# A change to a kernel

A Trainium2 kernel in raw Bass for eight cores. Each change is traced through the code before it is run; then its result is given, and at the end why.

## The inputs

From the reference program:

~~~python
kernel_name = 'mk_adaln_ffn_d1_seqx_r8_1b8680'
~~~

The reference program's inputs, by name, type and shape, before any split over the cores:

~~~text
x: float32 [128, 32, 512]
itok_B_0_23: int32 [128]
L0_cond_W: float32 [512, 512]
L0_cond_b: float32 [512]
L0_cond_lora_As: float32 [32, 512, 16]
L0_cond_lora_Bs: float32 [32, 16, 512]
L0_ffn_qweight_gu: uint32 [64, 2752]
L0_ffn_qzeros_gu: uint32 [4, 344]
L0_ffn_scales_gu: float32 [4, 2752]
L0_ffn_g_idx_gu: int32 [512]
L0_ffn_qweight_down: uint32 [172, 512]
L0_ffn_qzeros_down: uint32 [10, 64]
L0_ffn_scales_down: float32 [10, 512]
L0_ffn_g_idx_down: int32 [1376]
~~~

## The kernel

This version passes the check below. Parts that the changes do not touch are left out, as marked.

~~~python
from contextlib import ExitStack
import concourse.bass as bass
import numpy as np
from concourse import mybir
F32 = mybir.dt.float32
F32R = mybir.dt.float32r
BF16 = mybir.dt.bfloat16
I32 = mybir.dt.int32
U32 = mybir.dt.uint32
U16 = mybir.dt.uint16
U8 = mybir.dt.uint8
ALU = mybir.AluOpType
ACT = mybir.ActivationFunctionType
AX_X = mybir.AxisListType.X
CORES = 8
P = 128
D = 512
KT = D // P
F = 1376
FT = -(-F // P)
BATCHES, T = 128, 32
TOKENS = BATCHES * T // CORES
CORE_BATCHES = BATCHES // CORES
SLOTS, R = 32, 16
LB = P // R
LG = CORE_BATCHES // LB
LN = LB * T
LORA_SCALE = 2.0
NIBBLES = 8
BYTES = NIBBLES // 2
TILE_WORDS = P // NIBBLES
GU_GROUPS = D // P
D_GROUPS = F // P
GU_WORDS = F // NIBBLES
D_WORDS = D // NIBBLES
GU_BYTES = 2 * KT * F
Z_WORDS = 2 * GU_GROUPS * TILE_WORDS
LOW_NIBBLES = 0x0F0F0F0F
# ... lines 39 to 51 stand in the diff
INTS = I_SHIFT + 2
C_ONES = 0
C_BIAS = C_ONES + 2
# ... lines 55 to 59 left out
COLUMNS = C_MASK + LB
R_GU = FT * 2 * (GU_GROUPS - 1)
R_D = KT * (D_GROUPS - 1)
RATIOS = R_GU + R_D
# ... lines 64 to 74 stand in the diff
        def sb(name, shape, dt=F32):
            return ctx.enter_context(nc.sbuf_tensor(name, shape, dt))
        def sem(name):
            return ctx.enter_context(nc.semaphore(name))
        x_in = sb("x_in", [P, KT, TOKENS])
        x_hi = sb("x_hi", [P, KT, TOKENS], F32R)
        x_lo = sb("x_lo", [P, KT, TOKENS], F32R)
        wc_in = sb("wc_in", [P, KT, D])
        wc_hi = sb("wc_hi", [P, KT, D], F32R)
        wc_lo = sb("wc_lo", [P, KT, D], F32R)
# ... lines 85 to 98 stand in the diff
        zw_d = sb("zw_d", [P, FT, D_WORDS], U32)
        z_gu_sb = sb("z_gu_sb", [P, 2 * GU_GROUPS * F // 4], U32)
        z_d_sb = sb("z_d_sb", [P, FT, D // 4], U32)
        gu_sum = sb("gu_sum", [P, SUM_SLOTS, 2 * KT * P // 2], U16)
# ... lines 103 to 106 left out
        h_in = sb("h_in", [P, 2, TOKENS])
        columns_sb = sb("columns_sb", [P, COLUMNS])
        inverse = sb("inverse", [P, N_GU + N_D])
        ratios = sb("ratios", [P, RATIOS])
        squares = sb("squares", [P, RATIOS])
# ... lines 112 to 117 stand in the diff
        rows = sb("rows", [P, LG], U32)
        group = sb("group", [P, N_GROUPS])
        group_wrap = sb("group_wrap", [P, N_GROUPS])
        group_rows = sb("group_rows", [P, N_GROUPS], U32)
        scale_rows = sb("scale_rows", [P, KT], U32)
        odd = sb("odd", [P, 1])
        odd_rows_i = sb("odd_rows_i", [1, 1], I32)
        warm = sb("warm", [P, 1])
        h_hi, h_lo = x_hi, x_lo
        warm_operand = gu_sum[:, 0, :].bitcast(BF16)
        rank_mask = columns_sb[:, C_MASK:]
        zw_by_group = zw_gu[:].rearrange("p (g w) -> p g w", g=GU_GROUPS)
        z_by_group = z_gu_sb[:].rearrange("p (g w) -> p g w", g=GU_GROUPS)
        ones = columns_sb[:, C_ONES:C_ONES + 2]
        bias_col = columns_sb[:, C_BIAS:C_BIAS + KT]
# ... lines 133 to 138 left out
        wf = wc_in[:].rearrange("p k n -> p (k n)")
        general_w, general_s = wf[:, 0:2 * KT * P], wf[:, 2 * KT * P:]
# ... lines 141 to 153 stand in the diff
        rows_made, odd_made, odd_filled, odd_taken = (sem("rows_made"), sem("odd_made"), sem("odd_filled"),
                                                      sem("odd_taken"))
# ... lines 156 to 165 stand in the diff
        gu_filled = [sem(f"gu_filled{b}") for b in range(KT)]
        gu_passed = [sem(f"gu_passed{b}") for b in range(KT)]
        down_filled = [sem(f"down_filled{j}") for j in range(KT)]
        down_passed = [sem(f"down_passed{j}") for j in range(KT)]
        h_hi_made, h_lo_made = sem("h_hi_made"), sem("h_lo_made")
        last_h_hi_made, last_h_lo_made = sem("last_h_hi_made"), sem("last_h_lo_made")
        out_made, out_stored = sem("out_made"), sem("out_stored")
        group_rows_made, zeros_gathered = sem("group_rows_made"), sem("zeros_gathered")
        scale_rows_made, scales_gathered = sem("scale_rows_made"), sem("scales_gathered")
        w_scaled, w_hi_made, w_lo_made = sem("w_scaled"), sem("w_hi_made"), sem("w_lo_made")
        general_filled, general_gated, general_h_made = (sem("general_filled"), sem("general_gated"),
                                                         sem("general_h_made"))
        dw_scaled, dw_hi_made, dw_lo_made = sem("dw_scaled"), sem("dw_hi_made"), sem("dw_lo_made")
        general_done = sem("general_done")
# ... lines 180 to 186 left out
        def gu_bank(m, half):
            return m % 2 * 2 + half
        def gu_turn(m, g):
            return m // 2 * GU_GROUPS + g
        def gu_words(m):
# ... lines 192 to 197 stand in the diff
        def general_z_of(m, dt):
            words = slice(m * 2 * P // 4, (m * P + width(m)) * 2 // 4)
# ... lines 200 to 202 left out
        def _(sp):
            def load_q_gu(i, tiles):
                words = slice(gu_words(tiles.start).start, gu_words(tiles.stop - 1).stop)
# ... lines 206 to 215 stand in the diff
                    rows = slice(part * P // 2, (part + 1) * P // 2)
                    sp.dma_start(q_d_sb[rows, tiles.start:tiles.stop, :].rearrange("p m n -> p (m n)"), q_d[:, words]
                                 ).then_inc(q_d_loaded[i], 16)
            def load_q_d_tail():
                n = width(FT - 1) // 2
                for part in range(2):
                    sp.dma_start(q_d_sb[part * n:(part + 1) * n, FT - 1, :], q_d_tail).then_inc(q_d_loaded[2], 16)
# ... lines 223 to 236 stand in the diff
                sp.wait_ge(out_made, i + 1)
                sp.dma_start(outT[j * P:(j + 1) * P, :], x_in[:, j, :]).then_inc(out_stored, 16)
            sp.wait_ge(out_stored, 16 * KT)
        @block.gpsimd
        def _(pool):
# ... lines 242 to 245 left out
            def make_ratios():
# ... lines 247 to 256 left out
                pool.tensor_tensor(squares[:], ratios[:], ratios[:], ALU.mult).then_inc(squares_made, 1)
            def gate_up_weights(m):
                n = 2 * KT * width(m)
                if m >= GU_SLOTS:
                    old = m - GU_SLOTS
                    pool.wait_ge(gu_filled[gu_bank(old, 1)], gu_turn(old, GU_GROUPS))
                pool.wait_ge(gu_summed, m + 1)
                pool.tensor_scalar(gu_w[:, m % GU_SLOTS, 0:n], gu_sum[:, m % SUM_SLOTS, 0:n // 2].bitcast(U8),
                                   1.0, BIAS, ALU.mult, ALU.add).then_inc(gu_made, 1)
# ... lines 266 to 272 stand in the diff
            pool.wait_ge(rows_made, 1)
            for g in range(LG):
                gather(a_rows[:, g, :], lora_a, rows[:, g:g + 1], a_loaded[g])
# ... lines 276 to 296 stand in the diff
                        gather(zw_by_group[:, k, :], z_gu_rows, group_rows[:, k:k + 1], zeros_gathered)
                    for m in range(FT):
# ... lines 299 to 305 left out
                               scales_gathered)
                        h_low(m, 0)
# ... lines 308 to 314 stand in the diff
                act.dma_start(wc_in[:, k, :], wcT[k * P:(k + 1) * P, :]).then_inc(wc_loaded[k], 16)
            act.wait_ge(warm_step, 1)
            act.activation(warm[:], warm[:], ACT.Silu).then_inc(warm_step, 1)
            def x_high(k):
                act.wait_ge(x_loaded[k], 16)
                act.activation(x_hi[:, k, :], x_in[:, k, :], ACT.Copy).then_inc(x_hi_made, 1)
# ... lines 321 to 348 stand in the diff
                    act.activation(gu_ps[0:n, bank, :], gu_ps[0:n, bank, :], ACT.Copy,
                                   scale=r_gu[0:n, m, 0, g:g + 1]).then_inc(gu_passed[bank], 1)
                def silu(m):
                    n, bank = width(m), gu_bank(m, 0)
                    act.wait_ge(gu_filled[bank], gu_turn(m, GU_GROUPS))
                    if m >= 2:
# ... lines 355 to 394 stand in the diff
                        act.activation(gu_w[:, 0, 0:2 * KT * n], general_w[:, 0:2 * KT * n], ACT.Copy
                                       ).then_inc(w_hi_made, 1)
                        act.wait_ge(general_filled, 2 * m + 1)
                        act.activation(gate[0:n, 0], gu_ps[0:n, 0, :], ACT.Silu).then_inc(general_gated, 1)
                        act.wait_ge(dw_scaled, m + 1)
                        act.activation(d_w[0:n, 0, :], general_d[0:n, :], ACT.Copy).then_inc(dw_hi_made, 1)
                        act.wait_ge(general_h_made, m + 1)
                        act.activation(h_hi[0:n, m % H_SLOTS], h_in[0:n, 0], ACT.Copy).then_inc(h_hi_made, 1)
            in_both_forms(act, form)
        @block.vector
        def _(dve):
            steps = [0]
            def settle(instruction):
                steps[0] += 1
                instruction.then_inc(dve_step, 1)
                dve.wait_ge(dve_step, steps[0])
            def x_low(k):
                dve.wait_ge(x_hi_made, k + 1)
                dve.tensor_tensor(x_lo[:, k, :], x_in[:, k, :], x_hi[:, k, :].bitcast(F32),
                                  ALU.subtract).then_inc(x_lo_made, 1)
            def w_low(k):
# ... lines 416 to 434 stand in the diff
                settle(dve.tensor_tensor(group[:], groups, group_wrap[:], ALU.add))
                settle(dve.scalar_tensor_tensor(group[:], group[:], 0.0, ints_sb[:, I_LAST:I_LAST + N_GROUPS],
                                                ALU.max, ALU.min))
                dve.tensor_tensor(unequal[:, 0:N_GROUPS], group[:], ints_sb[:, I_EXPECT:I_EXPECT + N_GROUPS],
                                  ALU.not_equal)
            def invert_scales():
                dve.wait_ge(columns_loaded, 16)
                dve.reciprocal(inverse[:], columns_sb[:, C_GU:C_MASK]).then_inc(inverse_made, 1)
            def count_odd():
# ... lines 444 to 446 left out
                dve.reduce_sum(odd[:], unequal[:], axis=AX_X).then_inc(odd_made, 1)
            def flip(words):
                settle(dve.tensor_scalar(words, words, ALL_BITS, None, ALU.bitwise_xor))
            def unpack_low(apart, packed):
                dve.tensor_scalar(apart[:, 0], packed, LOW_NIBBLES, None, ALU.bitwise_and)
            def unpack_high(apart, packed):
                return dve.tensor_scalar(apart[:, 1], packed, 4, LOW_NIBBLES, ALU.logical_shift_right,
                                         ALU.bitwise_and)
            def gate_up_zeros(tiles):
                of = width(tiles.start) // NIBBLES
                words = slice(tiles.start * Z_WORDS, tiles.start * Z_WORDS + len(tiles) * 2 * GU_GROUPS * of)
                return (z_gu_sb[:, 2 * words.start:2 * words.stop].rearrange("p (t h c) -> p h t c", h=2, c=of),
                        zw_gu[:, words].rearrange("p (t c) -> p t c", c=of))
            def general_gate_up_zeros(g, of, words):
# ... lines 461 to 471 stand in the diff
                settle(dve.tensor_scalar(words, words, shift_main, LOW_NIBBLES, ALU.logical_shift_right,
                                         ALU.bitwise_and))
            def unpack_down(m):
                n = width(m)
                dve.wait_ge(q_d_loaded[0 if m < EARLY else 1 if m < FT - 1 else 2], 32)
# ... lines 477 to 479 left out
            def sum_gate_up(m):
                n = KT * width(m)
                unpack_gate_up(m)
                if m >= SUM_SLOTS:
                    dve.wait_ge(gu_made, m - SUM_SLOTS + 1)
                dve.tensor_tensor(gu_sum[:, m % SUM_SLOTS, 0:n].rearrange("p (g n) -> p g n", g=GU_GROUPS),
                                  q_of(m, U16), z_of(m, U16), ALU.add).then_inc(gu_summed, 1)
            def sum_down(m):
                n = width(m)
                unpack_down(m)
                if m >= SUM_SLOTS:
                    dve.wait_ge(d_made, m - SUM_SLOTS + 1)
                dve.tensor_tensor(d_sum[0:n, m % SUM_SLOTS], q_d_sb[0:n, m].bitcast(U16),
                                  z_d_sb[0:n, group_of(m)].bitcast(U16), ALU.add).then_inc(d_summed, 1)
            dve.memset(warm_operand, 0.0).then_inc(warm_zeros, 1)
            def ranks_masked(g):
                tokens = slice(g * LN, (g + 1) * LN)
                dve.wait_ge(ranks_filled, g + 1)
                dve.tensor_tensor(ranks[:, tokens].rearrange("p (b t) -> p b t", t=T),
# ... lines 499 to 546 stand in the diff
                    dve.tensor_scalar(gu_ps[0:n, bank, :], gu_ps[0:n, bank, :], r_gu[0:n, m, 1, g:g + 1], None,
                                      ALU.mult).then_inc(gu_passed[bank], 1)
                def inner(m):
                    n, bank = width(m), gu_bank(m, 1)
                    dve.wait_ge(gu_filled[bank], gu_turn(m, GU_GROUPS))
                    dve.wait_ge(gu_passed[gu_bank(m, 0)], gu_turn(m, GU_GROUPS))
                    if m >= 2:
                        dve.wait_ge(h_lo_made, m - 1)
                    dve.scalar_tensor_tensor(h_in[0:n, m % 2], gu_ps[0:n, bank, :],
                                             s_gu[0:n, m, 1, GU_GROUPS - 1:GU_GROUPS], gate[0:n, m % 2],
                                             ALU.mult, ALU.mult).then_inc(gu_passed[bank], 1)
                def pass_down(m, j):
# ... lines 559 to 604 stand in the diff
                                      h_hi[0:n, m % H_SLOTS].bitcast(F32), ALU.subtract
                                      ).then_inc(last_h_lo_made, 1)
                    for j in OUT_ORDER:
                        dve.wait_ge(down_filled[j], FT)
# ... lines 609 to 616 stand in the diff
                    flip(zw_d[:])
                    full = slice(0, (FT - 1) * 2 * TILE_WORDS)
                    rest = slice(full.stop, 2 * GU_WORDS)
                    for g in range(GU_GROUPS):
                        unpack_low(*general_gate_up_zeros(g, TILE_WORDS, full))
# ... lines 622 to 636 stand in the diff
                        settle(dve.scalar_tensor_tensor(w_by_group, q_of(m, U8), BIAS, general_z_of(m, U8), ALU.add, ALU.add))
                        dve.wait_ge(scales_gathered, 16 * (KT + 1) * (m + 1))
                        dve.tensor_tensor(w_by_group, w_by_group,
                                          general_s.rearrange("p (g n) -> p g n", g=GU_GROUPS)[:, :, 0:2 * n],
                                          ALU.mult).then_inc(w_scaled, 1)
                        dve.wait_ge(w_hi_made, m + 1)
                        dve.tensor_tensor(gu_w[:, 1, 0:2 * KT * n], w, gu_w[:, 0, 0:2 * KT * n].bitcast(F32),
                                          ALU.subtract).then_inc(w_lo_made, 1)
# ... lines 645 to 661 left out
        def _(pe):
            def split_product(out, w_hi, w_lo, v_hi, v_lo, start, stop):
                pe.matmul(out, w_hi, v_hi, start=start, stop=False)
                pe.matmul(out, w_hi, v_lo, start=False, stop=False)
                return pe.matmul(out, w_lo, v_hi, start=False, stop=stop)
# ... lines 667 to 675 left out
            def cond_low(k):
                cond_part(k, wc_lo, x_hi, (wc_lo_made, k + 1), (x_hi_made, k + 1))
            def turn_adapters(g):
                pe.wait_ge(a_loaded[g], 16)
                for k in range(KT):
                    part = slice(k * P, (k + 1) * P)
                    mm = pe.transpose(gu_ps[:, g, part], a_rows[:, g, part], ident[:])
                mm.then_inc(a_turned, 1)
# ... lines 684 to 690 left out
            cond_high(2)
            pe.wait_ge(ident_loaded, 16)
# ... lines 693 to 720 stand in the diff
                def gate_up(m, g):
                    n, t = width(m), gu_turn(m, g)
                    if g == 0:
                        pe.wait_ge(gu_made, m + 1)
                    if m == 0:
                        pe.wait_ge(y_lo_made, g + 1)
                    for half in range(2):
                        bank = gu_bank(m, half)
# ... lines 729 to 755 left out
                def down(m, js):
                    for j in js:
                        down_high(m, j)
                        down_low(m, j)
                if is_regular:
# ... lines 761 to 777 left out
                    down(m - 2, OUT_ORDER)
                    down(m - 1, FIRST_HALF)
# ... lines 780 to 787 stand in the diff
                    pe.wait_ge(y_lo_made, KT)
                    for m in range(FT):
                        n = width(m)
                        pe.wait_ge(w_lo_made, m + 1)
                        for half in range(2):
                            for k in range(KT):
                                at = (k * 2 + half) * n
                                mm = split_product(gu_ps[0:n, half, :], gu_w[:, 0, at:at + n], gu_w[:, 1, at:at + n],
                                                   y_hi[:, k, :], y_lo[:, k, :], k == 0, k == KT - 1)
                            mm.then_inc(general_filled, 1)
                        pe.wait_ge(dw_lo_made, m + 1)
                        pe.wait_ge(h_lo_made, m + 1)
                        for j in range(KT):
                            part = slice(j * P, (j + 1) * P)
                            mm = split_product(down_ps[:, j, :], d_w[0:n, 0, part], d_w[0:n, 1, part],
                                               h_hi[0:n, m % H_SLOTS], h_lo[0:n, m % H_SLOTS], m == 0, m == FT - 1)
                        mm.then_inc(general_done, 1)
            in_both_forms(pe, form)
# ... lines 806 to 812 stand in the diff
    ints[:, I_EXPECT:I_EXPECT + N_GROUPS] = [*range(KT), *map(group_of, range(FT))]
    ints[:, I_GROUP:I_GROUP + N_GROUPS] = ints[:, I_EXPECT:I_EXPECT + N_GROUPS]
# ... lines 815 to 817 left out
def tile_order(a, axis):
    a = np.moveaxis(np.asarray(a), axis, -1)
    n = a.shape[-1]
    cut = n // P * P
    parts = []
    for part, words in ((a[..., :cut], TILE_WORDS), (a[..., cut:], (n - cut) // NIBBLES)):
        if part.shape[-1]:
            by_nibble = part.reshape(*a.shape[:-1], -1, words, BYTES, 2)
            parts.append(np.moveaxis(by_nibble, -1, -3).reshape(*a.shape[:-1], -1))
    return np.moveaxis(np.concatenate(parts, -1), -1, axis)
# ... lines 828 to 830 left out
def kernel(**inputs):
# ... lines 832 to 834 left out
    tiles = [slice(m * P, m * P + width(m)) for m in range(FT)]
# ... lines 836 to 838 left out
    q_gu = np.concatenate([q[..., t].transpose(1, 0, 2, 3).reshape(half_tile, -1) for t in tiles], 1)
    z = a["L0_ffn_qzeros_gu"].reshape(GU_GROUPS, 2, GU_WORDS)
    words = [slice(t.start // NIBBLES, t.stop // NIBBLES) for t in tiles]
    s_gu = tile_order(a["L0_ffn_scales_gu"].reshape(GU_GROUPS, 2, F), 2)
    s_gu_rows = np.zeros((FT, GU_GROUPS, 2 * P), np.float32)
    s_d = tile_order(a["L0_ffn_scales_down"], 1)
    q = tile_order(a["L0_ffn_qweight_down"], 1)
    q_d = np.concatenate([by_bytes(q[w]) for w in words[:-1]], 1)
    ints = int_constants()
    ints[:, I_GROUP:I_GROUP + KT] = tile_order(a["L0_ffn_g_idx_gu"], 0).reshape(KT, P).T
    gidx_d = tile_order(a["L0_ffn_g_idx_down"], 0)
    columns = np.ones((P, COLUMNS), np.float32)
    columns[:, C_BIAS:C_BIAS + KT] = tile_order(a["L0_cond_b"], 0).reshape(KT, P).T
    s_col = np.ones((P, FT, 2, GU_GROUPS), np.float32)
    for m, t in enumerate(tiles):
# ... lines 854 to 856 left out
        s_gu_rows[m, :, :2 * n] = s_gu[:, :, t].reshape(GU_GROUPS, -1)
    columns[:, C_GU:C_D] = s_col.reshape(P, -1)
# ... lines 859 to 864 stand in the diff
        "lora_b": tile_order(a["L0_cond_lora_Bs"].reshape(SLOTS * R, D), 1),
        "q_gu": np.ascontiguousarray(q_gu).view(np.uint32),
        "z_gu": np.tile(np.concatenate([z[..., w].reshape(-1) for w in words]), (P, 1)),
# ... lines 868 to 870 left out
        "z_d": np.tile(a["L0_ffn_qzeros_down"].reshape(-1), (P, 1)),
        "z_d_rows": a["L0_ffn_qzeros_down"],
        "identity": np.eye(P, dtype=np.float32),
        "s_gu_rows": s_gu_rows.reshape(FT * GU_GROUPS, 2 * P),
        "s_d_rows": s_d,
# ... lines 876 to 888 stand in the diff
                           kind="ExternalInput").ap() for name in order]
    out = nc.dram_tensor("outT", (D, TOKENS), F32, kind="ExternalOutput").ap()
# ... lines 891 to 895 left out
~~~

## The check

Each version is built for the chip and then run in the instruction-level simulator with its race detector on. The run must end, and the outputs must be finite and agree with the reference within bounds. A version can fail by a data race, a semaphore race, a deadlock, NaN or inf, wrong values, a read of memory that it has not written, or a refusal by the build. The simulator fills memory that was never written with NaN and refuses most reads of bytes that still belong to an earlier tile.

## Change 1, to the kernel above

~~~diff
--- before.py
+++ after.py
@@ -39,13 +39,13 @@
 ALL_BITS = 0xFFFFFFFF
 BIAS = -16.0
 WARM_PRODUCTS = 12
-EARLY = 3
+EARLY, PREPARED = 3, 2
+ZEROS_OF = [range(0, 3), range(3, 7), range(7, 11)]
+DOWN_ZEROS_OF = [range(0, 4), range(4, 10)]
 GU_SLOTS, D_SLOTS, SUM_SLOTS, H_SLOTS = 6, 6, 3, 4
 N_GROUPS = KT + FT
-I_SLOT = 0
-I_GROUP = I_SLOT + LG
-I_RANK = I_GROUP + N_GROUPS
-I_COUNT = I_RANK + 1
+I_GROUP = 0
+I_COUNT = I_GROUP + N_GROUPS
 I_LAST = I_COUNT + N_GROUPS
 I_EXPECT = I_LAST + N_GROUPS
 I_SHIFT = I_EXPECT + N_GROUPS
@@ -64,11 +64,13 @@
 RATIO_MAX = 4096.0
 def width(m):
     return min(P, F - m * P)
-FIRST_HALF, SECOND_HALF = (0, 2), (1, 3)
+FIRST_HALF, SECOND_HALF = (0, 3), (1, 2)
 OUT_ORDER = FIRST_HALF + SECOND_HALF
+LAST_BANK = OUT_ORDER[-1]
+SCALAR_ONLY = (1, 2)
 def group_of(m):
     return min(m, D_GROUPS - 1)
-def adaln_ffn(nc, xT, ints, wcT, columns, lora_a, lora_b, q_gu, z_gu, z_gu_rows, q_d, q_d_tail, z_d, z_d_rows,
+def adaln_ffn(nc, xT, adapter_ints, ints, wcT, columns, lora_a, lora_b, q_gu, z_gu, z_gu_rows, q_d, q_d_tail, z_d, z_d_rows,
               identity,
               s_gu_rows, s_d_rows, outT):
     with ExitStack() as ctx:
@@ -85,14 +87,9 @@
         y_hi = sb("y_hi", [P, KT, TOKENS], F32R)
         y_lo = sb("y_lo", [P, KT, TOKENS], F32R)
         a_rows = sb("a_rows", [P, LG, D])
-        a_hi = sb("a_hi", [P, LG, KT * P], F32R)
-        a_lo = sb("a_lo", [P, LG, KT * P], F32R)
+        a_sb = sb("a_sb", [P, LG, KT * P])
         b_in = sb("b_in", [P, LG, D])
-        b_hi = sb("b_hi", [P, LG, D], F32R)
-        b_lo = sb("b_lo", [P, LG, D], F32R)
         ranks = sb("ranks", [P, TOKENS])
-        ranks_hi = sb("ranks_hi", [P, TOKENS], F32R)
-        ranks_lo = sb("ranks_lo", [P, TOKENS], F32R)
         q_gu_sb = sb("q_gu_sb", [P, GU_BYTES // 4], U32)
         q_d_sb = sb("q_d_sb", [P, FT, D // 4], U32)
         zw_gu = sb("zw_gu", [P, 2 * GU_GROUPS * GU_WORDS], U32)
@@ -112,6 +109,7 @@
         in_range = sb("in_range", [P, RATIOS])
         unequal = sb("unequal", [P, N_GROUPS + RATIOS])
         ints_sb = sb("ints_sb", [P, INTS], I32)
+        adapter_ints_sb = sb("adapter_ints_sb", [P, LG + 1], I32)
         ident = sb("ident", [P, P])
         slot = sb("slot", [P, LG])
         slot_wrap = sb("slot_wrap", [P, LG])
@@ -141,13 +139,14 @@
         general_d, general_sd = a_rows[:, 0, :], a_rows[:, 1, :]
         psum = ctx.enter_context(nc.psum_tensor("psum", [P, 2 * KT, TOKENS], F32))
         gu_ps, down_ps = psum[:, 0:KT, :], psum[:, KT:, :]
-        ints_loaded, columns_loaded, ident_loaded = sem("ints_loaded"), sem("columns_loaded"), sem("ident_loaded")
+        adapter_ints_loaded, ints_loaded = sem("adapter_ints_loaded"), sem("ints_loaded")
+        columns_loaded, ident_loaded = sem("columns_loaded"), sem("ident_loaded")
         x_loaded = [sem(f"x_loaded{k}") for k in range(KT)]
         wc_loaded = [sem(f"wc_loaded{k}") for k in range(KT)]
         a_loaded = [sem(f"a_loaded{g}") for g in range(LG)]
         b_loaded = sem("b_loaded")
-        z_gu_loaded = [sem(f"z_gu_loaded{i}") for i in range(2)]
-        z_d_loaded = sem("z_d_loaded")
+        z_gu_loaded = [sem(f"z_gu_loaded{i}") for i in range(3)]
+        z_d_loaded = [sem(f"z_d_loaded{i}") for i in range(2)]
         q_gu_loaded = [sem(f"q_gu_loaded{i}") for i in range(3)]
         q_d_loaded = [sem(f"q_d_loaded{i}") for i in range(3)]
         warm_step, warm_zeros, dve_step = sem("warm_step"), sem("warm_zeros"), sem("dve_step")
@@ -156,10 +155,8 @@
         inverse_made, ratios_made, squares_made = sem("inverse_made"), sem("ratios_made"), sem("squares_made")
         x_hi_made, x_lo_made, wc_hi_made = sem("x_hi_made"), sem("x_lo_made"), sem("wc_hi_made")
         wc_lo_made = sem("wc_lo_made")
-        a_turned, a_hi_made, a_lo_made = sem("a_turned"), sem("a_hi_made"), sem("a_lo_made")
-        b_hi_made, b_lo_made = sem("b_hi_made"), sem("b_lo_made")
+        a_turned, a_made = sem("a_turned"), sem("a_made")
         ranks_filled, ranks_made = sem("ranks_filled"), sem("ranks_made")
-        ranks_hi_made, ranks_lo_made = sem("ranks_hi_made"), sem("ranks_lo_made")
         cond_filled, y_hi_made, y_lo_made = sem("cond_filled"), sem("y_hi_made"), sem("y_lo_made")
         gu_summed, gu_made = sem("gu_summed"), sem("gu_made")
         d_summed, d_made = sem("d_summed"), sem("d_made")
@@ -192,6 +189,8 @@
             return slice(m * 2 * KT * P // 4, (m * P + width(m)) * 2 * KT // 4)
         def q_of(m, dt):
             return q_gu_sb[:, gu_words(m)].bitcast(dt).rearrange("p (g n) -> p g n", g=GU_GROUPS)
+        def zeros_words(tiles):
+            return slice(tiles.start * Z_WORDS, min(tiles.stop * Z_WORDS, 2 * GU_GROUPS * GU_WORDS))
         def z_of(m, dt):
             words = slice(m * 2 * Z_WORDS, m * 2 * Z_WORDS + KT * width(m) // 2)
             return z_gu_sb[:, words].bitcast(dt).rearrange("p (g n) -> p g n", g=GU_GROUPS)
@@ -206,10 +205,14 @@
                 for part in range(2):
                     sp.dma_start(q_gu_sb[part * P // 2:(part + 1) * P // 2, words], q_gu[:, words]
                                  ).then_inc(q_gu_loaded[i], 16)
-            def load_z_gu(i, words):
+            def load_z_gu(i):
+                words = zeros_words(ZEROS_OF[i])
                 sp.dma_start(zw_gu[:, words], z_gu[:, words]).then_inc(z_gu_loaded[i], 16)
-            def load_z_d():
-                sp.dma_start(zw_d[:, 0:D_GROUPS, :].rearrange("p g w -> p (g w)"), z_d).then_inc(z_d_loaded, 16)
+            def load_z_d(i):
+                tiles = DOWN_ZEROS_OF[i]
+                words = slice(tiles.start * D_WORDS, tiles.stop * D_WORDS)
+                sp.dma_start(zw_d[:, tiles.start:tiles.stop, :].rearrange("p g w -> p (g w)"), z_d[:, words]
+                             ).then_inc(z_d_loaded[i], 16)
             def load_q_d(i, tiles):
                 words = slice(tiles.start * D // 4, tiles.stop * D // 4)
                 for part in range(2):
@@ -223,14 +226,17 @@
             for k in range(KT):
                 sp.dma_start(x_in[:, k, :], xT[k * P:(k + 1) * P, :]).then_inc(x_loaded[k], 16)
             sp.dma_start(columns_sb[:], columns).then_inc(columns_loaded, 16)
-            load_z_gu(0, slice(0, EARLY * Z_WORDS))
+            sp.dma_start(ints_sb[:], ints).then_inc(ints_loaded, 16)
+            load_z_gu(0)
             load_q_gu(0, range(0, EARLY))
+            load_z_d(0)
+            load_z_gu(1)
             sp.wait_ge(b_loaded, 16 * LG)
-            load_z_d()
             load_q_d(0, range(0, EARLY))
-            load_z_gu(1, slice(EARLY * Z_WORDS, 2 * GU_GROUPS * GU_WORDS))
             load_q_gu(1, range(EARLY, 2 * EARLY))
             load_q_d(1, range(EARLY, FT - 1))
+            load_z_d(1)
+            load_z_gu(2)
             load_q_gu(2, range(2 * EARLY, FT))
             load_q_d_tail()
             for i, j in enumerate(OUT_ORDER):
@@ -266,7 +272,7 @@
             def down_weights(m):
                 n = width(m)
                 if m >= D_SLOTS:
-                    pool.wait_ge(down_filled[KT - 1], m - D_SLOTS + 1)
+                    pool.wait_ge(down_filled[LAST_BANK], m - D_SLOTS + 1)
                 pool.wait_ge(d_summed, m + 1)
                 pool.tensor_scalar(d_w[0:n, m % D_SLOTS, :], d_sum[0:n, m % SUM_SLOTS, :].bitcast(U8),
                                    1.0, BIAS, ALU.mult, ALU.add).then_inc(d_made, 1)
@@ -276,21 +282,30 @@
             for g in range(LG):
                 gather(b_in[:, g, :], lora_b, rows[:, g:g + 1], b_loaded)
             make_ratios()
-            for m in range(EARLY):
+            for m in range(PREPARED):
                 gate_up_weights(m)
             def form(is_regular):
+                def h_high(m):
+                    n, bank = width(m), gu_bank(m, 1)
+                    pool.wait_ge(gu_passed[bank], gu_turn(m, GU_GROUPS))
+                    if m >= H_SLOTS:
+                        pool.wait_ge(down_filled[LAST_BANK], m - H_SLOTS + 1)
+                    pool.tensor_scalar(h_hi[0:n, m % H_SLOTS], h_in[0:n, m % 2], 1.0, 0.0, ALU.mult, ALU.add
+                                       ).then_inc(h_hi_made, 1)
                 def h_low(m, h):
                     n = width(m)
                     pool.wait_ge(h_hi_made, m + 1)
                     pool.tensor_tensor(h_lo[0:n, m % H_SLOTS], h_in[0:n, h],
                                        h_hi[0:n, m % H_SLOTS].bitcast(F32), ALU.subtract).then_inc(h_lo_made, 1)
                 if is_regular:
-                    down_weights(0)
+                    gate_up_weights(2)
                     for m in range(1, FT):
                         if m + 2 < FT:
                             gate_up_weights(m + 2)
-                        down_weights(m)
+                        down_weights(m - 1)
+                        h_high(m - 1)
                         h_low(m - 1, (m - 1) % 2)
+                    down_weights(FT - 1)
                 else:
                     pool.wait_ge(group_rows_made, 1)
                     for k in range(KT):
@@ -308,7 +323,7 @@
             in_both_forms(pool, form)
         @block.scalar
         def _(act):
-            act.dma_start(ints_sb[:], ints).then_inc(ints_loaded, 16)
+            act.dma_start(adapter_ints_sb[:], adapter_ints).then_inc(adapter_ints_loaded, 16)
             for k in range(KT):
                 if k == 2:
                     act.dma_start(ident[:], identity).then_inc(ident_loaded, 16)
@@ -321,28 +336,20 @@
             def w_high(k):
                 act.wait_ge(wc_loaded[k], 16)
                 act.activation(wc_hi[:, k, :], wc_in[:, k, :], ACT.Copy).then_inc(wc_hi_made, 1)
-            def a_high(g):
+            def take_adapters(g):
                 act.wait_ge(a_turned, g + 1)
-                act.activation(a_hi[:, g, :], gu_ps[:, g, :], ACT.Copy).then_inc(a_hi_made, 1)
+                act.activation(a_sb[:, g, :], gu_ps[:, g, :], ACT.Copy).then_inc(a_made, 1)
             for k in range(KT):
                 x_high(k)
                 w_high(k)
             for g in range(LG):
-                a_high(g)
-            act.wait_ge(b_loaded, 16 * LG)
-            for g in range(LG):
-                act.activation(b_hi[:, g, :], b_in[:, g, :], ACT.Copy).then_inc(b_hi_made, 1)
-            for g in range(LG):
-                tokens = slice(g * LN, (g + 1) * LN)
-                act.wait_ge(ranks_made, g + 1)
-                act.activation(ranks_hi[:, tokens], ranks[:, tokens], ACT.Copy).then_inc(ranks_hi_made, 1)
+                take_adapters(g)
             act.wait_ge(columns_loaded, 16)
             def form(is_regular):
-                def y_high():
-                    for j in range(KT):
-                        act.wait_ge(cond_filled, j + 1)
-                        act.activation(y_hi[:, j, :], down_ps[:, j, :], ACT.Identity,
-                                       bias=bias_col[:, j:j + 1]).then_inc(y_hi_made, 1)
+                def y_high(j):
+                    act.wait_ge(cond_filled, j + 1)
+                    act.activation(y_hi[:, j, :], down_ps[:, j, :], ACT.Identity,
+                                   bias=bias_col[:, j:j + 1]).then_inc(y_hi_made, 1)
                 def pass_gate(m, g):
                     n, bank = width(m), gu_bank(m, 0)
                     act.wait_ge(gu_filled[bank], gu_turn(m, g + 1))
@@ -355,40 +362,39 @@
                         act.wait_ge(gu_passed[gu_bank(m, 1)], gu_turn(m, 0))
                     act.activation(gate[0:n, m % 2], gu_ps[0:n, bank, :], ACT.Silu,
                                    scale=s_gu[0:n, m, 0, GU_GROUPS - 1:GU_GROUPS]).then_inc(gu_passed[bank], 1)
-                def h_high(m):
-                    n, bank = width(m), gu_bank(m, 1)
-                    act.wait_ge(gu_passed[bank], gu_turn(m, GU_GROUPS))
-                    if m >= H_SLOTS:
-                        act.wait_ge(down_filled[KT - 1], m - H_SLOTS + 1)
-                    act.activation(h_hi[0:n, m % H_SLOTS], h_in[0:n, m % 2], ACT.Copy).then_inc(h_hi_made, 1)
                 def pass_down(m, j):
                     act.wait_ge(down_filled[j], m + 1)
                     act.activation(down_ps[:, j, :], down_ps[:, j, :], ACT.Copy,
                                    scale=r_d[:, j, m:m + 1]).then_inc(down_passed[j], 1)
-                y_high()
+                for j in range(KT - 1):
+                    y_high(j)
                 if is_regular:
                     act.wait_ge(ratios_made, 2)
                     for m in range(FT):
                         pass_gate(m, 0)
+                        if m == 0:
+                            y_high(KT - 1)
                         if m >= 1:
                             pass_gate(m - 1, 2)
                         pass_gate(m, 1)
                         if m >= 1:
                             silu(m - 1)
                         if 3 <= m < FT - 1:
-                            pass_down(m - 3, 1)
-                        if m == FT - 1:
-                            pass_gate(m, 2)
-                        if m >= 1:
-                            h_high(m - 1)
+                            for j in SECOND_HALF:
+                                pass_down(m - 3, j)
                         if 2 <= m < FT - 1:
                             pass_down(m - 2, 0)
-                    pass_down(FT - 4, 1)
+                            if m - 2 in SCALAR_ONLY:
+                                pass_down(m - 2, 3)
+                    pass_gate(FT - 1, 2)
+                    for j in SECOND_HALF:
+                        pass_down(FT - 4, j)
                     silu(FT - 1)
                     for j in OUT_ORDER:
                         pass_down(FT - 3, j)
                 else:
-                    act.wait_ge(gu_made, EARLY)
+                    y_high(KT - 1)
+                    act.wait_ge(gu_made, PREPARED)
                     for m in range(FT):
                         n = width(m)
                         act.wait_ge(w_scaled, m + 1)
@@ -416,19 +422,16 @@
                 dve.wait_ge(wc_hi_made, k + 1)
                 dve.tensor_tensor(wc_lo[:, k, :], wc_in[:, k, :], wc_hi[:, k, :].bitcast(F32),
                                   ALU.subtract).then_inc(wc_lo_made, 1)
-            def a_low(g):
-                dve.wait_ge(a_hi_made, g + 1)
-                dve.tensor_tensor(a_lo[:, g, :], gu_ps[:, g, :], a_hi[:, g, :].bitcast(F32),
-                                  ALU.subtract).then_inc(a_lo_made, 1)
             def adapter_rows():
-                dve.wait_ge(ints_loaded, 16)
-                slots = ints_sb[:, I_SLOT:I_SLOT + LG]
-                rank = ints_sb[:, I_RANK:I_RANK + 1].to_broadcast([P, LG])
+                dve.wait_ge(adapter_ints_loaded, 16)
+                slots = adapter_ints_sb[:, 0:LG]
+                rank = adapter_ints_sb[:, LG:].to_broadcast([P, LG])
                 settle(dve.tensor_scalar(slot_wrap[:], slots, 0.0, float(SLOTS), ALU.is_lt, ALU.mult))
                 settle(dve.tensor_tensor(slot[:], slots, slot_wrap[:], ALU.add))
                 settle(dve.tensor_scalar(slot[:], slot[:], 0.0, float(SLOTS - 1), ALU.max, ALU.min))
                 dve.scalar_tensor_tensor(rows[:], slot[:], float(R), rank, ALU.mult, ALU.add).then_inc(rows_made, 1)
             def check_groups():
+                dve.wait_ge(ints_loaded, 16)
                 groups = ints_sb[:, I_GROUP:I_GROUP + N_GROUPS]
                 settle(dve.scalar_tensor_tensor(group_wrap[:], groups, 0.0, ints_sb[:, I_COUNT:I_COUNT + N_GROUPS],
                                                 ALU.is_lt, ALU.mult))
@@ -461,11 +464,23 @@
                 return (z_by_group[:, g, 2 * words.start:2 * words.stop].rearrange("p (t h c) -> p h t c", h=2, c=of),
                         zw_by_group[:, g, words].rearrange("p (t c) -> p t c", c=of))
             def down_zeros(tiles):
-                return (z_d_sb[:, 0:tiles].rearrange("p m (j h c) -> p h (m j) c", h=2, c=TILE_WORDS),
-                        zw_d[:, 0:tiles].rearrange("p m (j c) -> p (m j) c", c=TILE_WORDS))
-            early_zeros = gate_up_zeros(range(0, EARLY))
-            later_zeros = gate_up_zeros(range(EARLY, FT - 1))
-            last_zeros = gate_up_zeros(range(FT - 1, FT))
+                ms = slice(tiles.start, tiles.stop)
+                return (z_d_sb[:, ms].rearrange("p m (j h c) -> p h (m j) c", h=2, c=TILE_WORDS),
+                        zw_d[:, ms].rearrange("p m (j c) -> p (m j) c", c=TILE_WORDS))
+            def prepare_gate_up_zeros(i):
+                dve.wait_ge(z_gu_loaded[i], 16)
+                flip(zw_gu[:, zeros_words(ZEROS_OF[i])])
+                full = range(ZEROS_OF[i].start, min(ZEROS_OF[i].stop, FT - 1))
+                unpack_low(*gate_up_zeros(full))
+                if full != ZEROS_OF[i]:
+                    unpack_low(*gate_up_zeros(range(FT - 1, FT)))
+                    unpack_high(*gate_up_zeros(range(FT - 1, FT)))
+                settle(unpack_high(*gate_up_zeros(full)))
+            def prepare_down_zeros(i):
+                dve.wait_ge(z_d_loaded[i], 16)
+                flip(zw_d[:, DOWN_ZEROS_OF[i].start:DOWN_ZEROS_OF[i].stop])
+                unpack_low(*down_zeros(DOWN_ZEROS_OF[i]))
+                settle(unpack_high(*down_zeros(DOWN_ZEROS_OF[i])))
             def unpack_gate_up(m):
                 dve.wait_ge(q_gu_loaded[min(m // EARLY, 2)], 32)
                 words = q_gu_sb[:, gu_words(m)]
@@ -499,48 +514,29 @@
                                   gu_ps[:, 2 + g, 0:LN].rearrange("p (b t) -> p b t", t=T),
                                   rank_mask.unsqueeze(2).to_broadcast([P, LB, T]), ALU.mult
                                   ).then_inc(ranks_made, 1)
-            def ranks_low(g):
-                tokens = slice(g * LN, (g + 1) * LN)
-                dve.wait_ge(ranks_hi_made, g + 1)
-                dve.tensor_tensor(ranks_lo[:, tokens], ranks[:, tokens], ranks_hi[:, tokens].bitcast(F32),
-                                  ALU.subtract).then_inc(ranks_lo_made, 1)
-            def b_low(g):
-                dve.wait_ge(b_hi_made, g + 1)
-                dve.tensor_tensor(b_lo[:, g, :], b_in[:, g, :], b_hi[:, g, :].bitcast(F32),
-                                  ALU.subtract).then_inc(b_lo_made, 1)
             adapter_rows()
             for k in range(KT):
                 x_low(k)
                 w_low(k)
-                if k == 0:
-                    check_groups()
+            check_groups()
             invert_scales()
-            for g in range(LG):
-                a_low(g)
-            dve.wait_ge(z_gu_loaded[0], 16)
-            flip(zw_gu[:, 0:EARLY * Z_WORDS])
-            unpack_low(*early_zeros)
-            settle(unpack_high(*early_zeros))
+            prepare_gate_up_zeros(0)
+            sum_gate_up(0)
             count_odd()
-            b_low(0)
             ranks_masked(0)
-            b_low(1)
+            sum_gate_up(1)
             ranks_masked(1)
-            for g in range(LG):
-                ranks_low(g)
-            sum_gate_up(0)
             dve.wait_ge(odd_filled, 1)
             dve.tensor_copy(odd_rows_i[:], gu_ps[0:1, 0, 0:1]).then_inc(odd_taken, 1)
-            sum_gate_up(1)
-            sum_gate_up(2)
+            prepare_gate_up_zeros(1)
+            prepare_down_zeros(0)
             before_forms = steps[0]
             def form(is_regular):
                 steps[0] = before_forms
-                def y_low():
-                    for j in range(KT):
-                        dve.wait_ge(y_hi_made, j + 1)
-                        dve.scalar_tensor_tensor(y_lo[:, j, :], down_ps[:, j, :], bias_col[:, j:j + 1],
-                                                 y_hi[:, j, :].bitcast(F32), ALU.add, ALU.subtract).then_inc(y_lo_made, 1)
+                def y_low(j):
+                    dve.wait_ge(y_hi_made, j + 1)
+                    dve.scalar_tensor_tensor(y_lo[:, j, :], down_ps[:, j, :], bias_col[:, j:j + 1],
+                                             y_hi[:, j, :].bitcast(F32), ALU.add, ALU.subtract).then_inc(y_lo_made, 1)
                 def pass_up(m, g):
                     n, bank = width(m), gu_bank(m, 1)
                     dve.wait_ge(gu_filled[bank], gu_turn(m, g + 1))
@@ -559,46 +555,34 @@
                     dve.wait_ge(down_filled[j], m + 1)
                     dve.tensor_scalar(down_ps[:, j, :], down_ps[:, j, :], r_d[:, j, m:m + 1], None,
                                       ALU.mult).then_inc(down_passed[j], 1)
-                y_low()
+                for j in range(KT - 1):
+                    y_low(j)
                 if is_regular:
                     for m in range(FT):
                         pass_up(m, 0)
                         if m == 0:
-                            dve.wait_ge(z_d_loaded, 16)
-                            flip(zw_d[:, 0:D_GROUPS])
-                        if m == 1:
-                            dve.wait_ge(z_gu_loaded[1], 16)
-                            flip(zw_gu[:, EARLY * Z_WORDS:])
+                            y_low(KT - 1)
                         if m >= 1:
                             pass_up(m - 1, 2)
-                        if m == 1:
-                            unpack_low(*later_zeros)
-                            unpack_low(*last_zeros)
                         pass_up(m, 1)
-                        if m == 0:
-                            unpack_low(*down_zeros(D_GROUPS))
-                            settle(unpack_high(*down_zeros(D_GROUPS)))
-                            sum_down(0)
-                        if m == 1:
-                            unpack_high(*later_zeros)
-                            settle(unpack_high(*last_zeros))
-                        if 1 <= m < FT - 2:
+                        if m + 2 < FT:
                             sum_gate_up(m + 2)
                         if m >= 1:
                             inner(m - 1)
-                        if m + 1 < FT:
-                            sum_down(m + 1)
-                        if m == FT - 1:
-                            pass_up(m, 2)
-                        if m >= 3:
-                            pass_down(m - 3, 3)
-                        if 2 <= m < FT - 1:
-                            pass_down(m - 2, 2)
+                            sum_down(m - 1)
+                        if 2 <= m < FT - 1 and m - 2 not in SCALAR_ONLY:
+                            pass_down(m - 2, 3)
+                        if m == 3:
+                            prepare_down_zeros(1)
+                        if m == 4:
+                            prepare_gate_up_zeros(2)
+                    pass_up(FT - 1, 2)
+                    sum_down(FT - 1)
                     m = FT - 1
                     n = width(m)
                     inner(m)
                     dve.wait_ge(gu_passed[gu_bank(m, 1)], gu_turn(m, GU_GROUPS))
-                    dve.wait_ge(down_filled[KT - 1], m - H_SLOTS + 1)
+                    dve.wait_ge(down_filled[LAST_BANK], m - H_SLOTS + 1)
                     dve.tensor_copy(h_hi[0:n, m % H_SLOTS], h_in[0:n, m % 2]).then_inc(last_h_hi_made, 1)
                     dve.wait_ge(last_h_hi_made, 1)
                     dve.tensor_tensor(h_lo[0:n, m % H_SLOTS], h_in[0:n, m % 2],
@@ -609,8 +593,9 @@
                         dve.scalar_tensor_tensor(x_in[:, j, :], down_ps[:, j, :], s_d[:, j, D_GROUPS - 1:],
                                                  x_in[:, j, :], ALU.mult, ALU.add).then_inc(out_made, 1)
                 else:
-                    dve.wait_ge(z_gu_loaded[1], 16)
-                    dve.wait_ge(z_d_loaded, 16)
+                    y_low(KT - 1)
+                    dve.wait_ge(z_gu_loaded[2], 16)
+                    dve.wait_ge(z_d_loaded[1], 16)
                     dve.tensor_copy(group_rows[:], group[:]).then_inc(group_rows_made, 1)
                     dve.wait_ge(zeros_gathered, 16 * (KT + FT))
                     flip(zw_gu[:])
@@ -622,15 +607,15 @@
                         unpack_high(*general_gate_up_zeros(g, TILE_WORDS, full))
                         unpack_low(*general_gate_up_zeros(g, width(FT - 1) // NIBBLES, rest))
                         unpack_high(*general_gate_up_zeros(g, width(FT - 1) // NIBBLES, rest))
-                    unpack_low(*down_zeros(FT))
-                    settle(unpack_high(*down_zeros(FT)))
+                    unpack_low(*down_zeros(range(FT)))
+                    settle(unpack_high(*down_zeros(range(FT))))
                     for m in range(FT):
                         n = width(m)
                         if m >= 1:
                             dve.wait_ge(general_done, m)
                         dve.tensor_scalar(scale_rows[:], group[:, 0:KT], float(GU_GROUPS * m), None, ALU.add
                                           ).then_inc(scale_rows_made, 1)
-                        if m >= EARLY:
+                        if m >= PREPARED:
                             unpack_gate_up(m)
                         w = general_w[:, 0:2 * KT * n]
                         w_by_group = w.rearrange("p (g n) -> p g n", g=GU_GROUPS)
@@ -693,28 +678,24 @@
             for g in range(LG):
                 turn_adapters(g)
             cond_high(3)
+            cond_low(2)
             for g in range(LG):
-                pe.wait_ge(a_lo_made, g + 1)
-                tokens = slice(g * LN, (g + 1) * LN)
+                pe.wait_ge(a_made, g + 1)
                 for k in range(KT):
-                    part = slice(k * P, (k + 1) * P)
-                    pe.wait_ge(x_lo_made, k + 1)
-                    mm = split_product(gu_ps[:, 2 + g, 0:LN], a_hi[:, g, part], a_lo[:, g, part],
-                                       x_hi[:, k, tokens], x_lo[:, k, tokens], k == 0, k == KT - 1)
+                    mm = pe.matmul(gu_ps[:, 2 + g, 0:LN], a_sb[:, g, k * P:(k + 1) * P],
+                                   x_in[:, k, g * LN:(g + 1) * LN], start=(k == 0), stop=(k == KT - 1))
                 mm.then_inc(ranks_filled, 1)
-            cond_low(2)
-            cond_low(3)
             pe.wait_ge(odd_made, 1)
             pe.matmul(gu_ps[0:1, 0, 0:2], odd[:], ones, start=True, stop=True).then_inc(odd_filled, 1)
+            cond_low(3)
             def adapters_up(j):
-                part = slice(j * P, (j + 1) * P)
                 for g in range(LG):
                     tokens = slice(g * LN, (g + 1) * LN)
-                    mm = split_product(down_ps[:, j, tokens], b_hi[:, g, part], b_lo[:, g, part],
-                                       ranks_hi[:, tokens], ranks_lo[:, tokens], False, g == LG - 1)
+                    pe.wait_ge(ranks_made, g + 1)
+                    mm = pe.matmul(down_ps[:, j, tokens], b_in[:, g, j * P:(j + 1) * P], ranks[:, tokens],
+                                   start=False, stop=(g == LG - 1))
                 mm.then_inc(cond_filled, 1)
-            pe.wait_ge(ranks_lo_made, LG)
-            pe.wait_ge(b_lo_made, LG)
+            pe.wait_ge(b_loaded, 16 * LG)
             for j in range(KT - 1):
                 adapters_up(j)
             def form(is_regular):
@@ -780,8 +761,8 @@
                     down_high(m, 0)
                     down(m - 1, (1,))
                     down_low(m, 0)
-                    down(m, (2,))
-                    down(m - 1, (3,))
+                    down(m, (3,))
+                    down(m - 1, (2,))
                     down(m, SECOND_HALF)
                 else:
                     adapters_up(KT - 1)
@@ -806,7 +787,6 @@
 def int_constants():
     p = np.arange(P)
     ints = np.zeros((P, INTS), np.int32)
-    ints[:, I_RANK] = p % R
     groups = np.array([GU_GROUPS] * KT + [D_GROUPS] * FT)
     ints[:, I_COUNT:I_COUNT + N_GROUPS] = groups
     ints[:, I_LAST:I_LAST + N_GROUPS] = groups - 1
@@ -859,6 +839,7 @@
     columns[:, C_D:C_MASK] = s_d.reshape(D_GROUPS, KT, P).transpose(2, 1, 0).reshape(P, -1)
     columns[:, C_MASK:] = LORA_SCALE * (np.arange(LB) == np.arange(P)[:, None] // R)
     shared = {
+        "ints": ints,
         "wcT": tile_order(tile_order(a["L0_cond_W"].T, 0), 1),
         "columns": columns,
         "lora_a": tile_order(a["L0_cond_lora_As"].transpose(0, 2, 1).reshape(SLOTS * R, D), 1),
@@ -876,13 +857,12 @@
     }
     x = a["x"].reshape(CORES, TOKENS, D)
     slots = a["itok_B_0_23"].reshape(CORES, LG, LB)
-    order = ("xT", "ints", "wcT", "columns", "lora_a", "lora_b", "q_gu", "z_gu", "z_gu_rows", "q_d", "q_d_tail",
-             "z_d", "z_d_rows", "identity", "s_gu_rows", "s_d_rows")
+    order = ("xT", "adapter_ints", "ints", "wcT", "columns", "lora_a", "lora_b", "q_gu", "z_gu", "z_gu_rows", "q_d",
+             "q_d_tail", "z_d", "z_d_rows", "identity", "s_gu_rows", "s_d_rows")
     maps = []
     for core in range(CORES):
-        own_ints = ints.copy()
-        own_ints[:, I_SLOT:I_SLOT + LG] = np.repeat(slots[core], R, axis=1).T
-        own = {"xT": tile_order(x[core].T, 0), "ints": own_ints}
+        own_ints = np.concatenate([np.repeat(slots[core], R, axis=1).T, np.arange(P)[:, None] % R], 1)
+        own = {"xT": tile_order(x[core].T, 0), "adapter_ints": own_ints.astype(np.int32)}
         maps.append({name: np.ascontiguousarray(v) for name, v in {**own, **shared}.items()})
     nc = bacc.Bacc("TRN2", target_bir_lowering=False)
     args = [nc.dram_tensor(name, maps[0][name].shape, mybir.dt.from_np(maps[0][name].dtype),
~~~

### Trace

1. Hunks in order.
- Constants: `EARLY, PREPARED = 3, 2`, `ZEROS_OF`, `DOWN_ZEROS_OF`. `I_SLOT` and `I_RANK` are gone.
- Bank halves: (0,3) and (1,2), with `LAST_BANK` = 2 and `SCALAR_ONLY` = (1,2).
- Adapters: `a_hi/a_lo/b_hi/b_lo/ranks_hi/ranks_lo` and their semaphores go; `a_sb` and `a_made` come.
- Loads: `adapter_ints` on ACT, `ints` on SP, three gate/up zero chunks, two down zero chunks.
- Pool: two tiles prepared early; `h_high` arrives; `down_weights` is delayed by one tile.
- ACT: `y_high(3)` follows `pass_gate(0, 0)`; it passes more down banks.
- DVE: `sum_gate_up(0)` and `(1)` move ahead of the rank work; zeros are prepared in pieces; `y_low(3)` moves.
- PE: plain fp32 adapter products, reordered around `cond_low`.
- Host: the new input and argument order.

2. Integers. `own_ints` has two slot columns plus `p % R`, shape [128, 3], equal to `adapter_ints_sb` [P, LG+1] with LG=2. `rank` reads column 2. `order` matches the signature: xT, adapter_ints, ints, wcT. `check_groups` now waits `ints_loaded`, which SP's DMA raises to 16. These match.

3. Zero chunks. `Z_WORDS` = 2·4·16 = 128. Chunks are words 0..384, 384..896, and 896..min(1408, 1376)=1376. For i=2, `full` = range(7,10) differs from range(7,11), so tile 10 is unpacked by its own calls. First uses: `sum_gate_up(3)` at m=1, after chunk 1, prepared before the forms; `sum_gate_up(7)` at m=5, after chunk 2 at m=4. Down tiles 0..3 are prepared before the forms, and 4..9 at m=3; `sum_down(4)` runs at m=5. Each read follows its `settle(unpack_high(...))`.

4. Could the general form collide with a late zero load? DVE has waited chunks 0 and 1 and down chunk 0 already, then waits `z_gu_loaded[2]` and `z_d_loaded[1]` before `group_rows_made`, which gates the gathers. Tiles 0 and 1 are already unpacked and `m >= PREPARED` unpacks the rest. ACT's `gu_made` wait for 2 covers the Pool writes to `gu_w`. Consistent.

5. Adapter products. PE transposes into gu banks 0 and 1; ACT copies to `a_sb` and raises `a_made`; PE waits g+1. The moving operand `x_in[:, k, ...]` is read directly. ACT's `a_made` comes after its four `x_loaded` waits in `x_high`, so the bytes are ordered. Ranks land in banks 2 and 3, and DVE masks them after `ranks_filled`. `adapters_up` waits `ranks_made` 1 then 2, and `b_loaded` 32. LN=256 fits a bank. The odd count writes bank 0 after both `a_made` waits, so ACT's reads of banks 0 and 1 are done.

6. Does moving `y_low(3)` and `y_high(3)` deadlock? `pass_gate(0,0)` and `pass_up(0,0)` need `gate_up(0,0)`, which asks only `y_lo_made` ≥ 1. Three are produced first. The position of the regular `adapters_up(3)` is left out, but neither placement around `gate_up(0,0)` makes a cycle, since its inputs are ranks and B rows.

7. Pool order, regular. First, `gate_up_weights(2)` needs DVE's `sum_gate_up(2)` at m=0, after `pass_up(0,1)`, which needs only tile 0 weights. At m=1: tile 3 sum, `sum_down(0)`, then `h_high(0)` after `inner(0)`. Middle, m=5: `gate_up_weights(7)` comes from DVE m=5; `down_weights(4)` and `h_high(4)` follow `inner(4)`, with `down_filled[2] >= 1`. End: `down_weights(10)` comes from the trailing `sum_down(10)`. DVE's last h waits `down_filled[2] >= 7`, matching slot 10%4=2 last used by tile 6. No cycle is seen in the printed order.

8. Down scaling coverage. Bank 0: tiles 0..7 in the ACT loop. Bank 3: tiles 1 and 2 on ACT, tiles 0 and 3..7 on DVE. Banks 1 and 2: tiles 0..6 in the loop, tile 7 after it. Tile 8: all four by ACT. Tiles 9 and 10 share a group. Each tile is passed once, and the two engines' increments on bank 3 are separated by `down_filled[3] >= m + 1`.

9. Now the earlier `sum_gate_up(0)`. Its destination is `gu_sum[:, 0, 0:512]`. Who else uses slot 0? `warm_operand = gu_sum[:, 0, :].bitcast(BF16)` is the same bytes. DVE zeroes it with `dve.memset(warm_operand, 0.0).then_inc(warm_zeros, 1)`. `WARM_PRODUCTS = 12` and the names say that PE reads it as a matmul operand. The PE lines themselves are left out, before `cond_high(2)`.

10. What ordered those PE reads before the overwrite formerly? `a_low(g)` waited `a_hi_made`; ACT raised that after `a_turned`; PE raised that after its transposes, later than the warm products. `ranks_masked` waited `ranks_filled` as well, also from PE. MATMULs complete in program order per the Trainium skill's TensorE page, so that chain covered the reads.

11. What orders them now? DVE waits before the write, one by one:
- `adapter_ints_loaded` (ACT DMA).
- `x_hi_made` and `wc_hi_made` 1..4. ACT raises these after `x_loaded`, `wc_loaded` and `warm_step`; the ACT side holds no `a_turned` wait until `take_adapters`.
- `ints_loaded`, `columns_loaded`, `z_gu_loaded[0]` and `q_gu_loaded[0]` 32. The SP DMAs before these hold no engine wait in printed lines; `b_loaded` is waited afterwards.
- `dve_step`, DVE's own.
- No `gu_made`, because m=0 < `SUM_SLOTS`.

Could `warm_step` carry PE's progress? It gates ACT's `Silu` over the SBUF tile `warm`, which must be filled by an engine that writes SBUF, and PE cannot. Its first increment is in left-out lines, but nothing printed ties it to PE.

12. So `dve.tensor_tensor(gu_sum[:, m % SUM_SLOTS, 0:n]...)` at m=0 writes bytes that PE's warm products read, with no PE-to-DVE edge. The first PE-derived waits on DVE are `ranks_filled` in `ranks_masked(0)`, after the write. The overview page states that engines are unordered without a semaphore. The outputs of the warm products are scratch, so the values would not betray it; only the ordering is broken.

13. Weighing. Bank scaling, slot reuse, zero chunks and adapter arithmetic hold as printed. The one fault is the write-after-read on `gu_sum` slot 0, made by moving `sum_gate_up(0)` while removing `a_low`. It exists on every schedule as a missing edge. The remaining doubt is the unseen PE warm block and the source of `warm_step`. The forecast is that the race detector reports the DVE write against the PE read.

Verdict before the run: it fails with a data race (chance of passing: 24 in 100).

### Result

The version failed with a data race.

~~~text
RaceCondition: Single-core race (core 0)
WRITE(gu_sum) without proper synchronization with prior op READ(gu_sum) which is PE instruction #12, but this WRITE is only synchronized with PE instructions through #0.
Prior Instruction I-1401 :  PE Matmult out=[dt.float32@psum_set+512:[[4096, 128], [1, 512]]] in=[dt.bfloat16@gu_sum_set:[[1536, 128], [1, 512]], dt.bfloat16@gu_sum_set:[[1536, 128], [1, 128]]] start_tensor_calc=True stop_tensor_calc=True tile_size=(128, 128) tile_position=(0, 0) 
Current Instruction I-818 : DVE TensorTensor wait:S[dve_step]>=9 out=[dt.uint16@gu_sum_set:[[1536, 128], [1, 512]]] in=[dt.uint16@q_gu_sb_set:[[5504, 128], [1, 512]], dt.uint16@z_gu_sb_set:[[5504, 128], [1, 512]]] op=AluOpType.add  update:S[gu_summed]++1
~~~

## Trying a fix

Steps 9 to 12 found this: I-818 is the DVE add of `sum_gate_up(0)`, waiting only on `dve_step`, and I-1401 a PE product reading `warm_operand`. Slot 2 suits the warm operand: its first add follows both `ranks_filled` waits, so tile 0 stays early without a new wait.

~~~diff
--- before.py
+++ after.py
@@ -123,5 +123,5 @@
         warm = sb("warm", [P, 1])
         h_hi, h_lo = x_hi, x_lo
-        warm_operand = gu_sum[:, 0, :].bitcast(BF16)
+        warm_operand = gu_sum[:, SUM_SLOTS - 1, :].bitcast(BF16)
         rank_mask = columns_sb[:, C_MASK:]
         zw_by_group = zw_gu[:].rearrange("p (g w) -> p g w", g=GU_GROUPS)
~~~

Slots 0 and 1 no longer share bytes with the warm products. Slot 2 is first overwritten by `sum_gate_up(2)` inside the regular form, after `ranks_masked(1)` and the `odd_filled` wait, the ordering slot 0 formerly had. The operand keeps its shape and no space or count changes. The risk is a second fault hidden behind the first, in the moved zero, rank or down-bank work, part of which rests on left-out PE lines. Chance of passing: 80 in 100.

The patched version passed the check.

The run confirms that the moved operand clears the race and that the rest of the change passes; no hunk was tested alone, and no chip ran it. The patch cures the fault: tiles 0 and 1 stay early, and no wait is added. In the forecast, "the ordering slot 0 formerly had" is false for `odd_filled`: the former `sum_gate_up(0)` preceded that wait. The risk named there partly rests on left-out PE lines.

## Why change 1 failed

An engine may overwrite bytes that another engine reads only after waiting on that reader's progress, directly or through a third engine. This is the semaphore rule of step 12, applied to `gu_sum` slot 0.

Before the change, `sum_gate_up(0)` stood after `a_low` and both `ranks_masked` calls, whose waits carried PE's progress to DVE.

A chip would have the same unordered accesses. The output is likely unharmed: the product lands in gu bank 1, and `turn_adapters(1)` later overwrites all 512 columns before ACT reads them.

The trace in hindsight. Steps 9 to 12 decided it: the alias on slot 0, the lost `a_low` chain, and the list of DVE waits without PE.

Step 1 is false in one detail: only `sum_gate_up(0)` moves ahead of all the rank work, since `sum_gate_up(1)` stands between `ranks_masked(0)` and `ranks_masked(1)`.

Step 6 is false in one detail: `gate_up(0, 0)` does not ask only for `y_lo_made`, since the printed code also has `pe.wait_ge(gu_made, m + 1)`. Pool raises that count for tile 0 before the forms, from the `sum_gate_up(0)` that DVE also runs before them, so the step's conclusion stands.

Step 9 inferred the PE read from names, as those lines are left out; the first message confirms it. Step 11's doubt over `warm_step` closes too, since DVE knew PE only through #0. The freedom from deadlock in steps 6 and 7 rests partly on left-out PE lines; the failing run stopped too early to show it, and the patched version ran to the end.

To carry over. When a buffer doubles as warm-up scratch and its first real write is moved earlier or a stage between them is deleted, list the waits that carried the reader's progress to the writer, and check that one still precedes the write.
